# A change to a kernel

A Trainium2 kernel in Tile for eight cores. Each change is traced through the code before it is run; then its result is given, and at the end why.

## The inputs

From the reference program:

~~~python
kernel_name = 'mk_xattn_ffn_d2_seqx_r4_84fd2f'
~~~

The reference program's inputs, by name, type and shape, before any split over the cores:

~~~text
x: bfloat16 [8, 256, 256]
ctx_1024: bfloat16 [8, 256, 256]
L0_xattn_ifgate_w: bfloat16 [16, 768]
L0_xattn_ifgate_b: bfloat16 [16]
L0_xattn_outnorm_w: bfloat16 [256]
L0_ffn_w1: bfloat16 [1024, 256]
L0_ffn_b1: bfloat16 [1024]
L0_ffn_w2: bfloat16 [256, 1024]
L0_ffn_b2: bfloat16 [256]
L1_ffn_Wg: bfloat16 [256, 8]
L1_ffn_bg: bfloat16 [8]
L1_ffn_W1: bfloat16 [8, 256, 1024]
L1_ffn_b1: bfloat16 [8, 1024]
L1_ffn_W2: bfloat16 [8, 1024, 256]
L1_ffn_b2: bfloat16 [8, 256]
~~~

## The kernel

This version passes the check below. Parts that the changes do not touch are left out, as marked.

~~~python
import numpy as np
from contextlib import ExitStack
from concourse import bass, mybir
from concourse.masks import make_identity
F32 = mybir.dt.float32
BF = mybir.dt.bfloat16
H16 = mybir.dt.float16
ACT = mybir.ActivationFunctionType
OP = mybir.AluOpType
AX = mybir.AxisListType
MESH = ("core_a", "core_b", "hbm")
NEG = -30000.0
MAGIC = 1536.0
LOGF = float(np.log(np.float32(1.0 - 10 * 1e-8)))
SC = float(1.0 / np.sqrt(32.0))
LNEXP = "natural_log_exp_and_others"
def input_shard_spec():
    return {"x": (MESH, None, None), "ctx_1024": (MESH, None, None)}
def kernel(tc, ins, outs):
    nc = tc.nc
    V, S, T, G, Y = nc.vector, nc.scalar, nc.tensor, nc.gpsimd, nc.sync
    out = outs[0]
    with ExitStack() as es:
        cst = es.enter_context(tc.tile_pool(name="cst", bufs=1))
        wrk = es.enter_context(tc.tile_pool(name="wrk", bufs=1))
        rot = es.enter_context(tc.tile_pool(name="rot", bufs=2))
        psm = es.enter_context(tc.tile_pool(name="psm", bufs=6, space=bass.MemoryType.PSUM))
        psp = es.enter_context(tc.tile_pool(name="psp", bufs=2, space=bass.MemoryType.PSUM))
        def bank(dt=F32, pool=None):
            n = 512 if dt == F32 else 1024
            return (pool or psm).tile([128, n], dt, tag="b", name="bk")
        def pbank(dt=F32):
            return bank(dt, psp)
        def after(inst):
            return tc.issue_after(getattr(inst, "ins", inst))
        acl = S.preload_act_table_set(LNEXP)
        x_in = cst.tile([128, 2, 256], BF, name="x_in")
        cx = cst.tile([128, 2, 258], BF, name="cx")
        ifw = cst.tile([128, 768], BF, name="ifw")
        V.memset(ifw[:].bitcast(F32), 0.0)
        ifb = cst.tile([1, 16], BF, name="ifb")
        w1n = cst.tile([128, 8, 256], BF, name="w1n")
        rows = cst.tile([1, 2, 256], BF, name="rows")
        w2n = cst.tile([128, 2, 1024], BF, name="w2n")
        b1r = cst.tile([128, 1024], BF, name="b1r")
        wg = cst.tile([128, 2, 8], BF, name="wg")
        bg = cst.tile([1, 8], BF, name="bg")
        mb1 = cst.tile([128, 8, 8], BF, name="mb1")
        mb2 = cst.tile([128, 256], BF, name="mb2")
        W1 = cst.tile([128, 8, 2, 1024], BF, name="W1")
        W2 = cst.tile([128, 8, 8, 256], BF, name="W2")
# ... lines 52 to 64 left out
        ms.enter_context(tc.manual_schedule(engines={mybir.EngineType.PE, mybir.EngineType.Activation, mybir.EngineType.DVE, mybir.EngineType.Pool}))
        onesf = cst.tile([128, 128], F32, name="onesf")
        V.memset(onesf[:], 1.0)
        onesb = cst.tile([1, 128], BF, name="onesb")
        V.memset(onesb[:], 1.0)
        idf = cst.tile([128, 128], F32, name="idf")
        G.affine_select(out=idf[:], in_=onesf[:], pattern=[[-1, 128]], base=0, channel_multiplier=1,
                        compare_op=OP.is_equal, fill=0.0)
        idb = cst.tile([128, 128], BF, name="idb")
        V.tensor_copy(idb[:], idf[:])
        utri = cst.tile([128, 128], H16, name="utri")
        G.affine_select(out=utri[:], in_=onesf[:], pattern=[[1, 128]], base=0, channel_multiplier=-1,
                        compare_op=OP.is_ge, fill=0.0)
        def cbias(v, name):
            t = cst.tile([128, 1], F32, name=name)
            V.memset(t[:], v)
            return t
        e5 = cbias(1e-5, "e5")
        e10 = cbias(1e-10, "e10")
        one1 = cbias(1.0, "one1")
        mg15 = cbias(-15.0, "mg15")
        KS = float(np.sqrt(32e-6))
        ebd = cbias(5e-5 / SC * KS, "ebd")
        ebm = cbias(float(-np.log(SC)), "ebm")
        idh = cst.tile([128, 128], H16, name="idh")
        V.tensor_copy(idh[:], idf[:])
        onesh = cst.tile([128, 128], H16, name="onesh")
        V.tensor_copy(onesh[:], onesf[:])
        onesB = cst.tile([128, 128], BF, name="onesB")
        V.tensor_copy(onesB[:], onesf[:])
        nid = cst.tile([128, 128], H16, name="nid")
        V.tensor_scalar(out=nid[:], in0=idf[:], scalar1=-1.0, scalar2=None, op0=OP.mult)
        sel = cst.tile([128, 8], H16, name="sel")
        V.tensor_tensor(out=sel[:], in0=idh[:, 0:8], in1=idh[:, 64:72], op=OP.add)
        gspT = wrk.tile([128, 256], H16, name="gspT")
        G.memset(gspT[:].bitcast(F32), 0.0)
        Gt = wrk.tile([128, 256], H16, name="Gt")
        G.memset(Gt[:].bitcast(F32), 0.0)
        kZ = cst.tile([128, 8, 256], BF, name="kZ")
        G.memset(kZ[:].rearrange("p a b -> p (a b)").bitcast(F32), 0.0)
        mk = cst.tile([128, 256], H16, name="mk")
        G.memset(mk[:].bitcast(F32), 0.0)
        G.affine_select(out=mk[:], in_=mk[:], pattern=[[1, 256]], base=0, channel_multiplier=-1,
                        compare_op=OP.is_ge, fill=NEG)
        nbig = cst.tile([8, 256], F32, name="nbig")
        G.memset(nbig[:], -3e38)
        va = cst.tile([128, 2, 8, 33], BF, name="va")
        G.memset(va[:, :, :, 32:33], 1.0)
        G.tensor_copy(va[:, :, :, 0:32], cx[:, :, 0:256].rearrange("p n (h d) -> p n h d", h=8))
        iar = wrk.tile([128, 256], BF, name="iar")
# ... lines 115 to 118 left out
        gwb = wrk.tile([128, 2, 128], BF, name="gwb")
        G.memset(gwb[:].rearrange("p a b -> p (a b)").bitcast(F32), 0.0)
        dti = cst.tile([128, 256], F32, name="dti")
# ... lines 122 to 131 left out
        def small(nm, n=1, dt=F32):
            return wrk.tile([128, n], dt, name=nm)
        fq = []
        def fill(n=1):
            for _ in range(n):
                if fq:
                    fq.pop(0)()
        class N:
            pass
        def ternary(wn, nm_, dstv):
            fl = wn[:].rearrange("p a b -> p (a b)")
            o = N()
            o.be = cst.tile([128, 1], F32, name=nm_ + "be")
            o.ib = cst.tile([128, 1], F32, name=nm_ + "ib")
            def p1():
                o.ter = rot.tile([128, 2, 2048], BF, tag="ter", name="ter", bufs=1)
                ab_ = o.ter[:, 0]
                U16 = mybir.dt.uint16
                V.tensor_scalar(out=ab_.bitcast(U16), in0=fl.bitcast(U16), scalar1=0x7FFF, scalar2=None, op0=OP.bitwise_and)
                pt = pbank()
                for q in range(4):
                    T.matmul(pt[:], lhsT=onesB[:], rhs=ab_[:, q * 512:(q + 1) * 512], start=(q == 0), stop=(q == 3))
                jk = rot.tile([128, 512], BF, tag="jk", name="jk", bufs=1)
                S.activation(out=jk[:], in_=pt[:], func=ACT.Copy, accum_out=o.be[:])
            def p2():
                V.tensor_scalar(out=o.be[:], in0=o.be[:], scalar1=1.0 / 262144.0, scalar2=1e-5, op0=OP.mult, op1=OP.max)
                V.reciprocal(o.ib[:], o.be[:])
            def p3():
                V.tensor_scalar(out=o.ter[:, 0], in0=fl, scalar1=o.ib[:], scalar2=192.0, op0=OP.mult, op1=OP.add)
            def p4():
                V.tensor_scalar(out=o.ter[:, 1], in0=o.ter[:, 0], scalar1=193.0, scalar2=191.0, op0=OP.min, op1=OP.max)
            fq.extend([p1, p2, p3, p4])
            for q in range(4):
                def p5(q=q):
                    pt = pbank(BF)
                    for j in range(4):
                        T.transpose(pt[:, j * 128:(j + 1) * 128], o.ter[:, 1, dstv[0](q, j)], idb[:])
                    d = dstv[1](q)
                    if q % 2:
                        S.activation(out=d, in_=pt[:, 0:512], func=ACT.Copy, bias=-192.0)
                    else:
                        V.tensor_scalar(out=d, in0=pt[:, 0:512], scalar1=-192.0, scalar2=None, op0=OP.add)
                fq.append(p5)
            return o
        w1T = cst.tile([128, 2, 1024], BF, name="w1T")
        w2T = cst.tile([128, 8, 256], BF, name="w2T")
        gain = cst.tile([128, 256], F32, name="gain")
        b2b = cst.tile([128, 256], F32, name="b2b")
        def frows():
            pb = pbank()
            T.matmul(pb[:, :], lhsT=onesb[:], rhs=rows[:].rearrange("o a b -> o (a b)"), start=True, stop=True)
            S.activation(out=gain[:], in_=pb[:, 0:256], func=ACT.Identity, bias=one1[:])
            S.copy(b2b[:], pb[:, 256:512])
        def i1(q, j):
            k, f = q // 2, (q % 2) * 4 + j
            return slice(f * 256 + k * 128, f * 256 + k * 128 + 128)
        def i2(q, j):
            ft, dh = q * 2 + j // 2, j % 2
            return slice(dh * 1024 + ft * 128, dh * 1024 + ft * 128 + 128)
        t1 = ternary(w1n, "w1", (i1, lambda q: w1T[:, q // 2, (q % 2) * 512:(q % 2) * 512 + 512]))
        fq.append(frows)
        kf = cst.tile([128, 2, 256], BF, name="kf")
        dec = cst.tile([128, 256], F32, name="dec")
        cT = cst.tile([128, 2, 256], BF, name="cT")
        cTf = cT[:].rearrange("p a b -> p (a b)")
        pk = cst.tile([128, 512], F32, name="pk")
        def k1():
            V.tensor_scalar(out=pk[:], in0=cTf, scalar1=0.0, scalar2=None, op0=OP.max)
            S.activation(out=dec[:], in_=dti[:], func=ACT.Exp, scale=LOGF)
            S.activation(out=pk[:], in_=pk[:], func=ACT.Ln, bias=one1[:], scale=1.0)
            G.affine_select(out=dec[:], in_=dec[:], pattern=[[1, 256]], base=0, channel_multiplier=-1,
                            compare_op=OP.is_ge, fill=0.0)
        def k2():
            V.scalar_tensor_tensor(out=pk[:], in0=cTf, scalar=0.0, in1=pk[:], op0=OP.min, op1=OP.add)
            S.activation(out=kf[:].rearrange("p a b -> p (a b)"), in_=pk[:], func=ACT.Exp, scale=5.0)
        fq.extend([k1, k2])
        t2 = ternary(w2n, "w2", (i2, lambda q: w2T[:, q * 2:(q + 1) * 2, :].rearrange("p a b -> p (a b)")))
        mvA = wrk.tile([128, 2, 2], F32, name="mvA")
        stA = wrk.tile([128, 2, 6], F32, name="stA")
        xn = wrk.tile([128, 2, 256], BF, name="xnA")
# ... lines 212 to 215 left out
        rsA = small("rsA", 2)
        S.activation(out=rsA[:], in_=mvA[:, :, 1], func=ACT.Ln, bias=e5[:], scale=1.0)
        S.activation(out=rsA[:], in_=rsA[:], func=ACT.Exp, scale=-0.5)
        pw = pbank(BF)
        for k in range(6):
            T.transpose(pw[:, k * 128:(k + 1) * 128], ifw[:, k * 128:(k + 1) * 128], idb[:])
        ifT = cst.tile([128, 6, 16], BF, name="ifT")
        S.copy(ifT[:], pw[:, 0:768].rearrange("p (k g) -> p k g", k=6)[:, :, 0:16])
# ... lines 224 to 227 left out
        for t in range(2):
            V.tensor_scalar(out=xn[:, t, :], in0=x_in[:, t, :], scalar1=mvA[:, t, 0:1], scalar2=rsA[:, t:t + 1], op0=OP.subtract, op1=OP.mult)
        S.copy(cTf, pc[:, 0:512])
        pq = bank(BF)
        for t in range(2):
            for c in range(2):
                T.transpose(pq[:, c * 256 + t * 128:c * 256 + t * 128 + 128], xn[:, t, c * 128:(c + 1) * 128], idb[:])
        qT = wrk.tile([128, 2, 256], BF, name="qT")
        V.tensor_copy(qT[:].rearrange("p a b -> p (a b)"), pq[:, 0:512])
        pg = pbank()
        for t in range(2):
            sl = slice(t * 128, (t + 1) * 128)
            o = pg[:, t * 16:t * 16 + 16]
            T.matmul(o, lhsT=onesb[:], rhs=ifb[:], start=True, stop=False)
# ... lines 242 to 245 left out
        r = wrk.tile([128, 2, 16], F32, name="r")
        S.activation(out=r[:].rearrange("p a b -> p (a b)"), in_=pg[:, 0:32], func=ACT.Exp, scale=2.0 / 15.0)
        V.tensor_scalar(out=r[:], in0=r[:], scalar1=1.0, scalar2=None, op0=OP.add)
        V.reciprocal(r[:], r[:])
        ef = wrk.tile([128, 2, 8], F32, name="ef")
        S.activation(out=ef[:], in_=r[:, :, 8:16], func=ACT.Exp, scale=30.0, bias=mg15[:])
        L = wrk.tile([128, 2, 8], F32, name="L")
        S.activation(out=L[:], in_=ef[:], func=ACT.Ln, bias=one1[:], scale=1.0)
        ig = wrk.tile([128, 2, 8], F32, name="ig")
        V.tensor_scalar(out=ig[:], in0=r[:, :, 0:8], scalar1=-30.0, scalar2=15.0, op0=OP.mult, op1=OP.add)
        def kz(p, eng):
            src = pc[p * 32:p * 32 + 32, 0:512].rearrange("q (c s) -> q c s", c=2)
            dst = kZ[p * 32:p * 32 + 32].rearrange("q (c h) s -> q c h s", c=2)[:, :, p, :]
            (S.copy if eng is S else V.tensor_copy)(dst, src)
        kz(0, V)
        kz(1, S)
        Lh = wrk.tile([128, 2, 2, 8], H16, name="Lh")
        V.tensor_copy(Lh[:, 0], L[:])
        V.tensor_tensor(out=Lh[:, 1], in0=L[:], in1=Lh[:, 0], op=OP.subtract)
        kz(2, V)
        kz(3, S)
        pcs = pbank()
        for i in range(2):
            T.matmul(pcs[:, 0:8], lhsT=utri[:], rhs=Lh[:, i, 0, :], start=(i == 0), stop=(i == 1))
        for i in range(2):
            T.matmul(pcs[:, 8:16], lhsT=onesh[:], rhs=Lh[:, i, 0, :], start=(i == 0), stop=False)
        for i in range(2):
            T.matmul(pcs[:, 8:16], lhsT=utri[:], rhs=Lh[:, i, 1, :], start=False, stop=(i == 1))
        gs = wrk.tile([128, 2, 8], F32, name="gs")
        V.tensor_tensor(out=gs[:].rearrange("p a b -> p (a b)"), in0=ig[:].rearrange("p a b -> p (a b)"), in1=pcs[:, 0:16], op=OP.add)
        pgt = pbank()
        for t in range(2):
            T.transpose(pgt[0:8, t * 128:(t + 1) * 128], gs[:, t, :], idf[:])
        V.tensor_tensor_scan(out=Gt[0:8, :], data0=pgt[0:8, 0:256], data1=nbig[:], initial=-3e38, op0=OP.max, op1=OP.max)
        S.copy(gspT[0:8, :], pgt[0:8, 0:256])
        V.tensor_tensor(out=gspT[64:72, :], in0=pgt[0:8, 0:256], in1=gspT[0:8, :], op=OP.subtract)
        csb = wrk.tile([128, 2, 8], F32, name="csb")
        S.copy(csb[:].rearrange("p a b -> p (a b)"), pcs[:, 0:16])
        groups = [([0, 1], 0), ([2, 3], 0), ([4, 5], 0), ([6, 7], 0), ([0, 1, 2, 3], 1), ([4, 5, 6, 7], 1)]
        scs = []
        for gi, (heads, s) in enumerate(groups):
# ... lines 287 to 291 left out
            sc = wrk.tile([128, 512], BF, name=f"sc{gi}")
            if gi % 2 == 0:
                S.copy(sc[:], psc[:])
            else:
                V.tensor_copy(sc[:], psc[:])
            scs.append(sc)
        args = []
        for gi, (heads, s) in enumerate(groups):
            pa = bank()
            w = 256 if s == 0 else 128
            nh = len(heads)
            av = pa[:].rearrange("p (h w) -> p h w", w=w)
            T.matmul(av, lhsT=idh[:], rhs=mk[:, 0:w].unsqueeze(1).to_broadcast([128, nh, w]), start=True, stop=False)
            T.matmul(av, lhsT=gspT[:, s * 128:(s + 1) * 128],
                     rhs=sel[:, heads[0]:heads[-1] + 1].unsqueeze(2).to_broadcast([128, nh, w]), start=False, stop=False)
            args.append(av)
        sTs = []
        for gi, (heads, s) in enumerate(groups):
            w = 256 if s == 0 else 128
            for i, h in enumerate(heads):
                T.matmul(args[gi][:, i, :], lhsT=nid[:, h:h + 1].to_broadcast([128, 128]), rhs=Gt[:, 256 - w:256], start=False, stop=(i == len(heads) - 1))
            D = rot.tile([128, 512], BF, tag="D", name="D", bufs=3)
            S.activation(out=D[:], in_=args[gi].rearrange("p h w -> p (h w)"), func=ACT.Exp)
            sT = wrk.tile([128, len(heads), w], BF, name=f"sT{gi}")
            V.tensor_tensor(out=sT[:].rearrange("p a b -> p (a b)"), in0=scs[gi][:], in1=D[:], op=OP.mult)
            sTs.append(sT)
        pgn = pbank(H16)
        for t in range(2):
            T.transpose(pgn[:, t * 128:(t + 1) * 128], Gt[:, t * 128:(t + 1) * 128], idh[:])
        nm = wrk.tile([128, 2, 8], F32, name="nm")
        V.tensor_tensor(out=nm[:], in0=csb[:], in1=pgn[:, 0:256].rearrange("p (a b) -> p a b", a=2)[:, :, 0:8], op=OP.subtract)
        em = wrk.tile([128, 2, 8], F32, name="em")
        S.activation(out=em[:], in_=nm[:], func=ACT.Exp, bias=ebm[:], scale=1.0)
        fill(9)
        x1 = wrk.tile([128, 2, 256], F32, name="x1")
# ... lines 327 to 335 left out
        sq = wrk.tile([128, 2, 8, 32], F32, name="sqA")
        og = wrk.tile([128, 2, 8, 32], F32, name="ogA")
        d = wrk.tile([128, 2, 8], F32, name="dA")
        ss = wrk.tile([128, 2, 8], F32, name="ssA")
        for t in range(2):
            pv = pvs[t]
            S.activation(out=sq[:, t], in_=pv[:, :, 0:32], func=ACT.Square)
            V.scalar_tensor_tensor(out=d[:, t], in0=pv[:, :, 32], scalar=-1.0, in1=em[:, t, :], op0=OP.mult, op1=OP.max)
            V.tensor_tensor(out=d[:, t], in0=d[:, t], in1=pv[:, :, 32], op=OP.max)
        S.activation(out=d[:], in_=d[:], func=ACT.Square, scale=KS, bias=ebd[:])
        for t in range(2):
            V.tensor_reduce(out=ss[:, t], in_=sq[:, t], axis=AX.X, op=OP.add)
        V.tensor_tensor(out=ss[:], in0=ss[:], in1=d[:], op=OP.add)
        S.activation(out=ss[:], in_=ss[:], func=ACT.Ln, scale=1.0 / 32.0)
        S.activation(out=ss[:], in_=ss[:], func=ACT.Exp, scale=-0.5)
        for t in range(2):
            V.tensor_tensor(out=og[:, t], in0=pvs[t][:, :, 0:32], in1=gain[:].rearrange("p (h d) -> p h d", d=32), op=OP.mult)
        for t in range(2):
            V.tensor_tensor(out=og[:, t], in0=og[:, t], in1=ss[:, t].unsqueeze(2).to_broadcast([128, 8, 32]), op=OP.mult)
            V.tensor_tensor(out=x1[:, t, :], in0=og[:, t].rearrange("p h d -> p (h d)"), in1=x_in[:, t, :], op=OP.add)
        def stats2(x, nm):
            st = wrk.tile([128, 2, 6], F32, name=nm + "st")
            mv = wrk.tile([128, 2, 2], F32, name=nm + "mv")
            for t in range(2):
                V.bn_stats(out=st[:, t, :], in_=x[:, t, :])
            for t in range(2):
                V.bn_aggr(out=mv[:, t, :], in_=st[:, t, :])
            return mv
        x1b = wrk.tile([128, 2, 256], F32, name="x1b")
        xc = wrk.tile([128, 2, 256], F32, name="xc")
        MB, cB, kB, ab, iab, icB, lnB = (wrk.tile([128, 2], F32, name=n) for n in ("MB", "cB", "kB", "abB", "iab", "icB", "lnB"))
        q1 = wrk.tile([128, 2, 256], H16, name="q1")
        q1T = wrk.tile([128, 2, 2, 128], BF, name="q1T")
# ... lines 369 to 371 left out
        S.activation(out=lnB[:], in_=mv[:, :, 1], func=ACT.Ln, scale=1.0 + 1e-5, bias=e10[:])
        S.activation(out=icB[:], in_=lnB[:], func=ACT.Exp, scale=0.5)
        S.activation(out=cB[:], in_=lnB[:], func=ACT.Exp, scale=-0.5)
        gpre = S.preload_act_table_set("gelu_and_others") if False else None
        for t in range(2):
            V.tensor_scalar(out=xc[:, t, :], in0=x1[:, t, :], scalar1=mv[:, t, 0:1], scalar2=None, op0=OP.subtract)
        for t in range(2):
            V.tensor_reduce(out=MB[:, t:t + 1], in_=xc[:, t, :], axis=AX.X, op=OP.max, apply_absolute_value=True)
        V.tensor_scalar(out=MB[:], in0=MB[:], scalar1=1e-10, scalar2=1.0 / 127.0, op0=OP.max, op1=OP.mult)
# ... lines 381 to 383 left out
        V.scalar_tensor_tensor(out=iab[:], in0=kB[:], scalar=t1.ib[:], in1=icB[:], op0=OP.mult, op1=OP.mult)
        V.scalar_tensor_tensor(out=ab[:], in0=MB[:], scalar=t1.be[:], in1=cB[:], op0=OP.mult, op1=OP.mult)
        p1 = bank(H16)
# ... lines 387 to 395 left out
        V.tensor_tensor(out=iar[64:65, :], in0=pr[0:1, 0:256], in1=iar[0:1, :], op=OP.subtract)
        hh = wrk.tile([128, 2, 1024], F32, name="hh")
        am = wrk.tile([128, 2, 2], F32, name="am")
        sqa = wrk.tile([128, 2, 2], F32, name="sqa")
        phs = []
        for t in range(2):
            for n in range(2):
                ph = bank()
                for k in range(2):
                    T.matmul(ph[:], lhsT=q1T[:, t, k, :], rhs=w1T[:, k, n * 512:(n + 1) * 512], start=(k == 0), stop=False)
                phs.append(ph)
        for t in range(2):
            for n in range(2):
                T.matmul(phs[t * 2 + n][:], lhsT=iar[:, t * 128:(t + 1) * 128], rhs=b1r[:, n * 512:(n + 1) * 512], start=False, stop=True)
        for t in range(2):
            for n in range(2):
                hv = hh[:, t, n * 512:(n + 1) * 512]
                S.activation(out=hv, in_=phs[t * 2 + n][:], func=ACT.Gelu, scale=ab[:, t:t + 1])
                V.tensor_reduce(out=am[:, t, n:n + 1], in_=hv, axis=AX.X, op=OP.max, apply_absolute_value=True)
        M2, s2, c2, k2_, ab2 = (wrk.tile([128, 2], F32, name=n) for n in ("M2", "s2", "c2", "k2", "ab2"))
        q2 = wrk.tile([128, 2, 1024], H16, name="q2")
        x2 = wrk.tile([128, 2, 256], F32, name="x2")
        q2T = wrk.tile([128, 2, 8, 128], BF, name="q2T")
        fill(100)
        jkb = wrk.tile([128, 1024], BF, name="jkb")
        for t in range(2):
            S.activation(out=jkb[:], in_=hh[:, t, :], func=ACT.Square, accum_out=s2[:, t:t + 1])
        S.preload_act_table_set(LNEXP)
        S.activation(out=c2[:], in_=s2[:], func=ACT.Ln, scale=1.0 / 1024.0, bias=e5[:])
        S.activation(out=c2[:], in_=c2[:], func=ACT.Exp, scale=-0.5)
        V.tensor_tensor(out=M2[:], in0=am[:, :, 0], in1=am[:, :, 1], op=OP.max)
        V.tensor_scalar(out=M2[:], in0=M2[:], scalar1=float(1e-5 * np.sqrt(1e-5)), scalar2=1.0 / 127.0, op0=OP.max, op1=OP.mult)
        V.reciprocal(k2_[:], M2[:])
        p2s = []
        for t in range(2):
            V.tensor_scalar(out=q2[:, t], in0=hh[:, t], scalar1=k2_[:, t:t + 1], scalar2=MAGIC, op0=OP.mult, op1=OP.add)
            p2 = bank(H16)
            for j in range(8):
                T.transpose(p2[:, j * 128:(j + 1) * 128], q2[:, t, j * 128:(j + 1) * 128], idh[:])
            p2s.append(p2)
        for t in range(2):
            S.activation(out=q2T[:, t, 4:8].rearrange("p a b -> p (a b)"), in_=p2s[t][:, 512:1024], func=ACT.Copy, bias=-MAGIC)
            V.tensor_scalar(out=q2T[:, t, 0:4].rearrange("p a b -> p (a b)"), in0=p2s[t][:, 0:512], scalar1=-MAGIC, scalar2=None, op0=OP.add)
        V.scalar_tensor_tensor(out=ab2[:], in0=M2[:], scalar=t2.be[:], in1=c2[:], op0=OP.mult, op1=OP.mult)
        pys = []
        for t in range(2):
# ... lines 442 to 445 left out
        for t in range(2):
            V.scalar_tensor_tensor(out=x2[:, t, :], in0=pys[t][:, 0:256], scalar=ab2[:, t:t + 1], in1=x1b[:, t, :],
                                   op0=OP.mult, op1=OP.add)
        qf = wrk.tile([128, 2, 2, 128], BF, name="qf")
        rs_ = small("rsC", 2)
        x3 = wrk.tile([128, 2, 256], F32, name="x3")
        mv = stats2(x2, "C")
        S.activation(out=rs_[:], in_=mv[:, :, 1], func=ACT.Ln, bias=e5[:], scale=1.0)
        S.activation(out=rs_[:], in_=rs_[:], func=ACT.Exp, scale=-0.5)
        pp = wrk.tile([128, 2, 256], F32, name="pp")
        mm = wrk.tile([128, 2, 256], F32, name="mm")
        qn = wrk.tile([128, 2, 256], BF, name="qn")
# ... lines 458 to 465 left out
        for t in range(2):
# ... lines 467 to 469 left out
            if t == 0:
                V.tensor_copy(qf[:, t].rearrange("p a b -> p (a b)"), pqc[:, 0:256])
            else:
                S.copy(qf[:, t].rearrange("p a b -> p (a b)"), pqc[:, 0:256])
        p0s, C0s, pos = [], [], []
        for t in range(2):
# ... lines 476 to 479 left out
            C0 = wrk.tile([128, 256], BF, name=f"C0{t}")
# ... lines 481 to 486 left out
        for t in range(2):
            po = bank()
            for s in range(t + 1):
                T.matmul(po[:, 0:257], lhsT=C0s[t][:, s * 128:(s + 1) * 128], rhs=cx[:, s, 0:257], start=(s == 0), stop=(s == t))
            pos.append(po)
        rc = small("rc", 2)
        for t in range(2):
# ... lines 494 to 497 left out
        xT = wrk.tile([128, 2, 256], BF, name="xT")
        xTl = wrk.tile([128, 2, 256], BF, name="xTl")
        rsD = small("rsD", 2)
        xh = wrk.tile([128, 2, 256], BF, name="xh")
        xl = wrk.tile([128, 2, 256], BF, name="xl")
        xf = wrk.tile([128, 2, 256], F32, name="xf")
        mv = stats2(x3, "D")
        S.activation(out=rsD[:], in_=mv[:, :, 1], func=ACT.Ln, bias=e5[:], scale=1.0)
        S.activation(out=rsD[:], in_=rsD[:], func=ACT.Exp, scale=-0.5)
        for t in range(2):
            V.tensor_scalar(out=xh[:, t, :], in0=x3[:, t, :], scalar1=mv[:, t, 0:1], scalar2=rsD[:, t:t + 1], op0=OP.subtract, op1=OP.mult)
        for t in range(2):
            pqd = bank(BF)
# ... lines 511 to 513 left out
        mb1f = cst.tile([128, 8, 8], F32, name="mb1f")
        V.tensor_copy(mb1f[:], mb1[:])
        ob = wrk.tile([128, 2, 256], BF, name="ob")
        acc = wrk.tile([128, 2, 256], F32, name="acc")
        gw = wrk.tile([128, 2, 8], F32, name="gw")
        lg = wrk.tile([128, 2, 8], F32, name="lg")
        m8 = wrk.tile([128, 2, 8], F32, name="m8")
        df, th, wl = small("df", 2), small("thg", 2), small("wl", 2)
        ga = wrk.tile([128, 2, 8], F32, name="ga")
        gwT = wrk.tile([128, 256], BF, name="gwT")
        def gate1():
            for t in range(2):
                V.tensor_scalar(out=xf[:, t], in0=x3[:, t, :], scalar1=mv[:, t, 0:1], scalar2=rsD[:, t:t + 1], op0=OP.subtract, op1=OP.mult)
                V.tensor_tensor(out=xl[:, t, :], in0=xf[:, t], in1=xh[:, t, :], op=OP.subtract)
            pql = pbank(BF)
            for t in range(2):
                for k in range(2):
                    T.transpose(pql[:, k * 256 + t * 128:k * 256 + t * 128 + 128], xl[:, t, k * 128:(k + 1) * 128], idb[:])
            V.tensor_copy(xTl[:].rearrange("p a b -> p (a b)"), pql[:, 0:512])
        def gate2():
            pl = pbank()
            for t in range(2):
# ... lines 536 to 544 left out
            V.tensor_tensor(out=df[:], in0=m8[:, :, 0], in1=m8[:, :, 1], op=OP.subtract)
        def gate3():
            S.activation(out=th[:], in_=df[:], func=ACT.Tanh, scale=0.5)
            V.tensor_scalar(out=wl[:], in0=th[:], scalar1=-0.5, scalar2=0.5, op0=OP.mult, op1=OP.add)
            for t in range(2):
                V.tensor_scalar(out=ga[:, t, :], in0=lg[:, t, :], scalar1=m8[:, t, 0:1], scalar2=th[:, t:t + 1], op0=OP.is_ge, op1=OP.mult)
                V.tensor_scalar(out=gw[:, t, :], in0=lg[:, t, :], scalar1=m8[:, t, 1:2], scalar2=wl[:, t:t + 1], op0=OP.is_ge, op1=OP.mult)
            V.tensor_tensor(out=gw[:], in0=gw[:], in1=ga[:], op=OP.add)
            V.tensor_copy(gwb[:, :, 0:8], gw[:])
            pgw = pbank(BF)
            for t in range(2):
                T.transpose(pgw[:, t * 128:(t + 1) * 128], gwb[:, t, :], idb[:])
            V.tensor_copy(gwT[:], pgw[:, 0:256])
        def gate4():
            pbb = pbank()
            for t in range(2):
                T.matmul(pbb[:, t * 256:(t + 1) * 256], lhsT=gwT[:, t * 128:(t + 1) * 128], rhs=mb2[:], start=True, stop=True)
            V.tensor_tensor(out=acc[:].rearrange("p a b -> p (a b)"), in0=pbb[:], in1=x3[:].rearrange("p a b -> p (a b)"), op=OP.add)
        hTs = {}
        def up(e):
            hT = rot.tile([128, 8, 256], BF, tag="hT", name="hT", bufs=2)
            hTs[e] = hT
            wv = W1[:, e].rearrange("p n (q j) -> p n j q", j=8)
            for j2 in range(4):
# ... lines 569 to 573 left out
                for jj in range(2):
                    j = j2 * 2 + jj
                    S.activation(out=hT[:, j, :], in_=ph[:, jj * 256:(jj + 1) * 256], func=ACT.Gelu, bias=mb1f[:, e, j:j + 1], scale=1.0)
        def down(e):
            hT = hTs[e]
            py = pbank()
            for t in range(2):
                for j in range(8):
                    T.matmul(py[:, t * 256:(t + 1) * 256], lhsT=hT[:, j, t * 128:(t + 1) * 128], rhs=W2[:, e, j, :], start=(j == 0), stop=(j == 7))
            for t in range(2):
                dst = ob if e == 7 else acc
                V.scalar_tensor_tensor(out=dst[:, t, :], in0=py[:, t * 256:(t + 1) * 256], scalar=gw[:, t, e:e + 1], in1=acc[:, t, :],
                                       op0=OP.mult, op1=OP.add)
# ... lines 587 to 598 left out
        every = rot.tile([128, 8, 512], BF, tag="ter", name="every", bufs=1)
        obf = ob[:].rearrange("p a b -> p (a b)")
        with tc.collective(replica_groups=[list(range(8))], shared_outs=[every[:]], sems=1) as cc:
            (recv,) = cc.sems
            cc.remote_dma_broadcast_einops(every[:], obf, remote_sem=recv, repeat="R p f -> S p R f")
            cc.wait_inc(recv, 16, acquire=[every[:]])
# ... lines 605 to 608 left out
~~~

## The check

Each version is built for the chip and then run in the instruction-level simulator with its race detector on. The run must end, and the outputs must be finite and agree with the reference within bounds. A version can fail by a data race, a semaphore race, a deadlock, NaN or inf, wrong values, a read of memory that it has not written, or a refusal by the build. The simulator fills memory that was never written with NaN and refuses most reads of bytes that still belong to an earlier tile. Tile gives a tile its slot at its first write; tiles of one tag take their slots in the order in which the code first writes them, while other ready work may be reordered; a deadlock over slots is found when the kernel is built.

## Change 1, to the kernel above

~~~diff
--- before.py
+++ after.py
@@ -24,8 +24,13 @@
         cst = es.enter_context(tc.tile_pool(name="cst", bufs=1))
         wrk = es.enter_context(tc.tile_pool(name="wrk", bufs=1))
         rot = es.enter_context(tc.tile_pool(name="rot", bufs=2))
-        psm = es.enter_context(tc.tile_pool(name="psm", bufs=6, space=bass.MemoryType.PSUM))
+        psm = es.enter_context(tc.tile_pool(name="psm", bufs=5, space=bass.MemoryType.PSUM))
         psp = es.enter_context(tc.tile_pool(name="psp", bufs=2, space=bass.MemoryType.PSUM))
+        psw = es.enter_context(tc.tile_pool(name="psw", bufs=1, space=bass.MemoryType.PSUM))
+        pwarm = psw.tile([128, 512], F32, name="pwarm")
+        def warm(n):
+            for _ in range(n):
+                T.matmul(pwarm[:], lhsT=onesB[:], rhs=onesB[:, 0:1].to_broadcast([128, 512]), start=True, stop=True)
         def bank(dt=F32, pool=None):
             n = 512 if dt == F32 else 1024
             return (pool or psm).tile([128, n], dt, tag="b", name="bk")
@@ -131,47 +136,44 @@
             Y.dma_start(out=W2[:, e], in_=ins["L1_ffn_W2"][e].rearrange("(p j) d -> p j d", j=8))
         def small(nm, n=1, dt=F32):
             return wrk.tile([128, n], dt, name=nm)
-        fq = []
-        def fill(n=1):
-            for _ in range(n):
-                if fq:
-                    fq.pop(0)()
         class N:
             pass
-        def ternary(wn, nm_, dstv):
+        def ternary(wn, nm_, idx, dsts):
             fl = wn[:].rearrange("p a b -> p (a b)")
             o = N()
             o.be = cst.tile([128, 1], F32, name=nm_ + "be")
             o.ib = cst.tile([128, 1], F32, name=nm_ + "ib")
-            def p1():
+            cs = cst.tile([128, 1], F32, name=nm_ + "cs")
+            def absv():
+                U16 = mybir.dt.uint16
                 o.ter = rot.tile([128, 2, 2048], BF, tag="ter", name="ter", bufs=1)
-                ab_ = o.ter[:, 0]
-                U16 = mybir.dt.uint16
-                V.tensor_scalar(out=ab_.bitcast(U16), in0=fl.bitcast(U16), scalar1=0x7FFF, scalar2=None, op0=OP.bitwise_and)
-                pt = pbank()
-                for q in range(4):
-                    T.matmul(pt[:], lhsT=onesB[:], rhs=ab_[:, q * 512:(q + 1) * 512], start=(q == 0), stop=(q == 3))
-                jk = rot.tile([128, 512], BF, tag="jk", name="jk", bufs=1)
-                S.activation(out=jk[:], in_=pt[:], func=ACT.Copy, accum_out=o.be[:])
-            def p2():
-                V.tensor_scalar(out=o.be[:], in0=o.be[:], scalar1=1.0 / 262144.0, scalar2=1e-5, op0=OP.mult, op1=OP.max)
+                V.tensor_scalar(out=o.ter[:, 0].bitcast(U16), in0=fl.bitcast(U16), scalar1=0x7FFF, scalar2=None, op0=OP.bitwise_and)
+            def colsum():
+                o.pt = pbank()
+                for q in range(16):
+                    T.matmul(o.pt[:, 0:1], lhsT=o.ter[:, 0, q * 128:(q + 1) * 128], rhs=onesB[:, 0:1], start=(q == 0), stop=(q == 15))
+            def total(eng):
+                (S.copy if eng is S else V.tensor_copy)(cs[:], o.pt[:, 0:1])
+                T.matmul(o.pt[:, 1:2], lhsT=onesf[:], rhs=cs[:], start=True, stop=True)
+            def beta():
+                V.tensor_scalar(out=o.be[:], in0=o.pt[:, 1:2], scalar1=1.0 / 262144.0, scalar2=1e-5, op0=OP.mult, op1=OP.max)
                 V.reciprocal(o.ib[:], o.be[:])
-            def p3():
+            def rnd():
                 V.tensor_scalar(out=o.ter[:, 0], in0=fl, scalar1=o.ib[:], scalar2=192.0, op0=OP.mult, op1=OP.add)
-            def p4():
-                V.tensor_scalar(out=o.ter[:, 1], in0=o.ter[:, 0], scalar1=193.0, scalar2=191.0, op0=OP.min, op1=OP.max)
-            fq.extend([p1, p2, p3, p4])
-            for q in range(4):
-                def p5(q=q):
-                    pt = pbank(BF)
-                    for j in range(4):
-                        T.transpose(pt[:, j * 128:(j + 1) * 128], o.ter[:, 1, dstv[0](q, j)], idb[:])
-                    d = dstv[1](q)
-                    if q % 2:
-                        S.activation(out=d, in_=pt[:, 0:512], func=ACT.Copy, bias=-192.0)
-                    else:
-                        V.tensor_scalar(out=d, in0=pt[:, 0:512], scalar1=-192.0, scalar2=None, op0=OP.add)
-                fq.append(p5)
+            def clip(eng):
+                eng.tensor_scalar(out=o.ter[:, 1], in0=o.ter[:, 0], scalar1=193.0, scalar2=191.0, op0=OP.min, op1=OP.max)
+            def tr(q):
+                pt = pbank(BF)
+                for j in range(8):
+                    T.transpose(pt[:, j * 128:(j + 1) * 128], o.ter[:, 1, idx(q, j)], idb[:])
+                return pt
+            def ev(q, h, pt, eng):
+                d, src = dsts(q * 2 + h), pt[:, h * 512:(h + 1) * 512]
+                if eng is S:
+                    S.activation(out=d, in_=src, func=ACT.Copy, bias=-192.0)
+                else:
+                    V.tensor_scalar(out=d, in0=src, scalar1=-192.0, scalar2=None, op0=OP.add)
+            o.absv, o.colsum, o.total, o.beta, o.rnd, o.clip, o.tr, o.ev = absv, colsum, total, beta, rnd, clip, tr, ev
             return o
         w1T = cst.tile([128, 2, 1024], BF, name="w1T")
         w2T = cst.tile([128, 8, 256], BF, name="w2T")
@@ -182,30 +184,18 @@
             T.matmul(pb[:, :], lhsT=onesb[:], rhs=rows[:].rearrange("o a b -> o (a b)"), start=True, stop=True)
             S.activation(out=gain[:], in_=pb[:, 0:256], func=ACT.Identity, bias=one1[:])
             S.copy(b2b[:], pb[:, 256:512])
-        def i1(q, j):
-            k, f = q // 2, (q % 2) * 4 + j
+        def i1(k, f):
             return slice(f * 256 + k * 128, f * 256 + k * 128 + 128)
         def i2(q, j):
-            ft, dh = q * 2 + j // 2, j % 2
+            ft, dh = q * 4 + j // 2, j % 2
             return slice(dh * 1024 + ft * 128, dh * 1024 + ft * 128 + 128)
-        t1 = ternary(w1n, "w1", (i1, lambda q: w1T[:, q // 2, (q % 2) * 512:(q % 2) * 512 + 512]))
-        fq.append(frows)
+        t1 = ternary(w1n, "w1", i1, lambda q: w1T[:, q // 2, (q % 2) * 512:(q % 2) * 512 + 512])
+        t2 = ternary(w2n, "w2", i2, lambda q: w2T[:, q * 2:(q + 1) * 2, :].rearrange("p a b -> p (a b)"))
         kf = cst.tile([128, 2, 256], BF, name="kf")
         dec = cst.tile([128, 256], F32, name="dec")
         cT = cst.tile([128, 2, 256], BF, name="cT")
         cTf = cT[:].rearrange("p a b -> p (a b)")
         pk = cst.tile([128, 512], F32, name="pk")
-        def k1():
-            V.tensor_scalar(out=pk[:], in0=cTf, scalar1=0.0, scalar2=None, op0=OP.max)
-            S.activation(out=dec[:], in_=dti[:], func=ACT.Exp, scale=LOGF)
-            S.activation(out=pk[:], in_=pk[:], func=ACT.Ln, bias=one1[:], scale=1.0)
-            G.affine_select(out=dec[:], in_=dec[:], pattern=[[1, 256]], base=0, channel_multiplier=-1,
-                            compare_op=OP.is_ge, fill=0.0)
-        def k2():
-            V.scalar_tensor_tensor(out=pk[:], in0=cTf, scalar=0.0, in1=pk[:], op0=OP.min, op1=OP.add)
-            S.activation(out=kf[:].rearrange("p a b -> p (a b)"), in_=pk[:], func=ACT.Exp, scale=5.0)
-        fq.extend([k1, k2])
-        t2 = ternary(w2n, "w2", (i2, lambda q: w2T[:, q * 2:(q + 1) * 2, :].rearrange("p a b -> p (a b)")))
         mvA = wrk.tile([128, 2, 2], F32, name="mvA")
         stA = wrk.tile([128, 2, 6], F32, name="stA")
         xn = wrk.tile([128, 2, 256], BF, name="xnA")
@@ -216,6 +206,7 @@
         rsA = small("rsA", 2)
         S.activation(out=rsA[:], in_=mvA[:, :, 1], func=ACT.Ln, bias=e5[:], scale=1.0)
         S.activation(out=rsA[:], in_=rsA[:], func=ACT.Exp, scale=-0.5)
+        warm(3)
         pw = pbank(BF)
         for k in range(6):
             T.transpose(pw[:, k * 128:(k + 1) * 128], ifw[:, k * 128:(k + 1) * 128], idb[:])
@@ -228,12 +219,18 @@
         for t in range(2):
             V.tensor_scalar(out=xn[:, t, :], in0=x_in[:, t, :], scalar1=mvA[:, t, 0:1], scalar2=rsA[:, t:t + 1], op0=OP.subtract, op1=OP.mult)
         S.copy(cTf, pc[:, 0:512])
+        S.activation(out=dec[:], in_=dti[:], func=ACT.Exp, scale=LOGF)
+        G.affine_select(out=dec[:], in_=dec[:], pattern=[[1, 256]], base=0, channel_multiplier=-1,
+                        compare_op=OP.is_ge, fill=0.0)
+        warm(1)
         pq = bank(BF)
         for t in range(2):
             for c in range(2):
                 T.transpose(pq[:, c * 256 + t * 128:c * 256 + t * 128 + 128], xn[:, t, c * 128:(c + 1) * 128], idb[:])
         qT = wrk.tile([128, 2, 256], BF, name="qT")
         V.tensor_copy(qT[:].rearrange("p a b -> p (a b)"), pq[:, 0:512])
+        V.tensor_scalar(out=pk[:], in0=cTf, scalar1=0.0, scalar2=None, op0=OP.max)
+        t1.absv()
         pg = pbank()
         for t in range(2):
             sl = slice(t * 128, (t + 1) * 128)
@@ -245,6 +242,9 @@
                 T.matmul(o, lhsT=qT[:, c, sl], rhs=ifT[:, c, :], start=False, stop=(c == 1))
         r = wrk.tile([128, 2, 16], F32, name="r")
         S.activation(out=r[:].rearrange("p a b -> p (a b)"), in_=pg[:, 0:32], func=ACT.Exp, scale=2.0 / 15.0)
+        t1.colsum()
+        warm(4)
+        S.activation(out=pk[:], in_=pk[:], func=ACT.Ln, bias=one1[:], scale=1.0)
         V.tensor_scalar(out=r[:], in0=r[:], scalar1=1.0, scalar2=None, op0=OP.add)
         V.reciprocal(r[:], r[:])
         ef = wrk.tile([128, 2, 8], F32, name="ef")
@@ -257,6 +257,7 @@
             src = pc[p * 32:p * 32 + 32, 0:512].rearrange("q (c s) -> q c s", c=2)
             dst = kZ[p * 32:p * 32 + 32].rearrange("q (c h) s -> q c h s", c=2)[:, :, p, :]
             (S.copy if eng is S else V.tensor_copy)(dst, src)
+        t1.total(S)
         kz(0, V)
         kz(1, S)
         Lh = wrk.tile([128, 2, 2, 8], H16, name="Lh")
@@ -264,7 +265,7 @@
         V.tensor_tensor(out=Lh[:, 1], in0=L[:], in1=Lh[:, 0], op=OP.subtract)
         kz(2, V)
         kz(3, S)
-        pcs = pbank()
+        pcs = bank()
         for i in range(2):
             T.matmul(pcs[:, 0:8], lhsT=utri[:], rhs=Lh[:, i, 0, :], start=(i == 0), stop=(i == 1))
         for i in range(2):
@@ -273,12 +274,16 @@
             T.matmul(pcs[:, 8:16], lhsT=utri[:], rhs=Lh[:, i, 1, :], start=False, stop=(i == 1))
         gs = wrk.tile([128, 2, 8], F32, name="gs")
         V.tensor_tensor(out=gs[:].rearrange("p a b -> p (a b)"), in0=ig[:].rearrange("p a b -> p (a b)"), in1=pcs[:, 0:16], op=OP.add)
-        pgt = pbank()
+        pgt = bank()
         for t in range(2):
             T.transpose(pgt[0:8, t * 128:(t + 1) * 128], gs[:, t, :], idf[:])
+        V.scalar_tensor_tensor(out=pk[:], in0=cTf, scalar=0.0, in1=pk[:], op0=OP.min, op1=OP.add)
+        S.activation(out=kf[:].rearrange("p a b -> p (a b)"), in_=pk[:], func=ACT.Exp, scale=5.0)
+        warm(2)
         V.tensor_tensor_scan(out=Gt[0:8, :], data0=pgt[0:8, 0:256], data1=nbig[:], initial=-3e38, op0=OP.max, op1=OP.max)
         S.copy(gspT[0:8, :], pgt[0:8, 0:256])
         V.tensor_tensor(out=gspT[64:72, :], in0=pgt[0:8, 0:256], in1=gspT[0:8, :], op=OP.subtract)
+        t1.beta()
         csb = wrk.tile([128, 2, 8], F32, name="csb")
         S.copy(csb[:].rearrange("p a b -> p (a b)"), pcs[:, 0:16])
         groups = [([0, 1], 0), ([2, 3], 0), ([4, 5], 0), ([6, 7], 0), ([0, 1, 2, 3], 1), ([4, 5, 6, 7], 1)]
@@ -295,7 +300,11 @@
             else:
                 V.tensor_copy(sc[:], psc[:])
             scs.append(sc)
-        args = []
+        t1.rnd()
+        t1.clip(V)
+        t2.absv()
+        frows()
+        sTs = []
         for gi, (heads, s) in enumerate(groups):
             pa = bank()
             w = 256 if s == 0 else 128
@@ -304,17 +313,16 @@
             T.matmul(av, lhsT=idh[:], rhs=mk[:, 0:w].unsqueeze(1).to_broadcast([128, nh, w]), start=True, stop=False)
             T.matmul(av, lhsT=gspT[:, s * 128:(s + 1) * 128],
                      rhs=sel[:, heads[0]:heads[-1] + 1].unsqueeze(2).to_broadcast([128, nh, w]), start=False, stop=False)
-            args.append(av)
-        sTs = []
-        for gi, (heads, s) in enumerate(groups):
-            w = 256 if s == 0 else 128
             for i, h in enumerate(heads):
-                T.matmul(args[gi][:, i, :], lhsT=nid[:, h:h + 1].to_broadcast([128, 128]), rhs=Gt[:, 256 - w:256], start=False, stop=(i == len(heads) - 1))
+                T.matmul(av[:, i, :], lhsT=nid[:, h:h + 1].to_broadcast([128, 128]), rhs=Gt[:, 256 - w:256], start=False, stop=(i == len(heads) - 1))
             D = rot.tile([128, 512], BF, tag="D", name="D", bufs=3)
-            S.activation(out=D[:], in_=args[gi].rearrange("p h w -> p (h w)"), func=ACT.Exp)
+            S.activation(out=D[:], in_=pa[:], func=ACT.Exp)
             sT = wrk.tile([128, len(heads), w], BF, name=f"sT{gi}")
             V.tensor_tensor(out=sT[:].rearrange("p a b -> p (a b)"), in0=scs[gi][:], in1=D[:], op=OP.mult)
             sTs.append(sT)
+        t2.colsum()
+        t2.total(S)
+        t2.beta()
         pgn = pbank(H16)
         for t in range(2):
             T.transpose(pgn[:, t * 128:(t + 1) * 128], Gt[:, t * 128:(t + 1) * 128], idh[:])
@@ -322,7 +330,9 @@
         V.tensor_tensor(out=nm[:], in0=csb[:], in1=pgn[:, 0:256].rearrange("p (a b) -> p a b", a=2)[:, :, 0:8], op=OP.subtract)
         em = wrk.tile([128, 2, 8], F32, name="em")
         S.activation(out=em[:], in_=nm[:], func=ACT.Exp, bias=ebm[:], scale=1.0)
-        fill(9)
+        t2.rnd()
+        t2.clip(G)
+        wt = [t1.tr(0), t1.tr(1)]
         x1 = wrk.tile([128, 2, 256], F32, name="x1")
         pvs = []
         for t in range(2):
@@ -342,12 +352,20 @@
             S.activation(out=sq[:, t], in_=pv[:, :, 0:32], func=ACT.Square)
             V.scalar_tensor_tensor(out=d[:, t], in0=pv[:, :, 32], scalar=-1.0, in1=em[:, t, :], op0=OP.mult, op1=OP.max)
             V.tensor_tensor(out=d[:, t], in0=d[:, t], in1=pv[:, :, 32], op=OP.max)
+        t1.ev(0, 0, wt[0], S)
+        t1.ev(0, 1, wt[0], S)
         S.activation(out=d[:], in_=d[:], func=ACT.Square, scale=KS, bias=ebd[:])
+        t1.ev(1, 0, wt[1], S)
         for t in range(2):
             V.tensor_reduce(out=ss[:, t], in_=sq[:, t], axis=AX.X, op=OP.add)
         V.tensor_tensor(out=ss[:], in0=ss[:], in1=d[:], op=OP.add)
         S.activation(out=ss[:], in_=ss[:], func=ACT.Ln, scale=1.0 / 32.0)
         S.activation(out=ss[:], in_=ss[:], func=ACT.Exp, scale=-0.5)
+        t1.ev(1, 1, wt[1], S)
+        wt = [t2.tr(0), t2.tr(1)]
+        warm(4)
+        t2.ev(0, 0, wt[0], S)
+        t2.ev(0, 1, wt[0], S)
         for t in range(2):
             V.tensor_tensor(out=og[:, t], in0=pvs[t][:, :, 0:32], in1=gain[:].rearrange("p (h d) -> p h d", d=32), op=OP.mult)
         for t in range(2):
@@ -372,7 +390,10 @@
         S.activation(out=lnB[:], in_=mv[:, :, 1], func=ACT.Ln, scale=1.0 + 1e-5, bias=e10[:])
         S.activation(out=icB[:], in_=lnB[:], func=ACT.Exp, scale=0.5)
         S.activation(out=cB[:], in_=lnB[:], func=ACT.Exp, scale=-0.5)
-        gpre = S.preload_act_table_set("gelu_and_others") if False else None
+        t2.ev(1, 0, wt[1], S)
+        t2.ev(1, 1, wt[1], S)
+        S.preload_act_table_set("gelu_and_others")
+        warm(4)
         for t in range(2):
             V.tensor_scalar(out=xc[:, t, :], in0=x1[:, t, :], scalar1=mv[:, t, 0:1], scalar2=None, op0=OP.subtract)
         for t in range(2):
@@ -404,38 +425,58 @@
                 for k in range(2):
                     T.matmul(ph[:], lhsT=q1T[:, t, k, :], rhs=w1T[:, k, n * 512:(n + 1) * 512], start=(k == 0), stop=False)
                 phs.append(ph)
-        for t in range(2):
             for n in range(2):
                 T.matmul(phs[t * 2 + n][:], lhsT=iar[:, t * 128:(t + 1) * 128], rhs=b1r[:, n * 512:(n + 1) * 512], start=False, stop=True)
-        for t in range(2):
-            for n in range(2):
-                hv = hh[:, t, n * 512:(n + 1) * 512]
-                S.activation(out=hv, in_=phs[t * 2 + n][:], func=ACT.Gelu, scale=ab[:, t:t + 1])
-                V.tensor_reduce(out=am[:, t, n:n + 1], in_=hv, axis=AX.X, op=OP.max, apply_absolute_value=True)
+        warm(6)
         M2, s2, c2, k2_, ab2 = (wrk.tile([128, 2], F32, name=n) for n in ("M2", "s2", "c2", "k2", "ab2"))
         q2 = wrk.tile([128, 2, 1024], H16, name="q2")
         x2 = wrk.tile([128, 2, 256], F32, name="x2")
         q2T = wrk.tile([128, 2, 8, 128], BF, name="q2T")
-        fill(100)
         jkb = wrk.tile([128, 1024], BF, name="jkb")
+        C2 = float(1e-5 * np.sqrt(1e-5))
+        def amax(t, n):
+            V.tensor_reduce(out=am[:, t, n:n + 1], in_=hh[:, t, n * 512:(n + 1) * 512], axis=AX.X, op=OP.max, apply_absolute_value=True)
+        def mx(t, i):
+            c1 = slice(t, t + 1)
+            if i == 0:
+                V.tensor_tensor(out=M2[:, c1], in0=am[:, t, 0:1], in1=am[:, t, 1:2], op=OP.max)
+            elif i == 1:
+                V.tensor_scalar(out=M2[:, c1], in0=M2[:, c1], scalar1=C2, scalar2=1.0 / 127.0, op0=OP.max, op1=OP.mult)
+            else:
+                V.reciprocal(k2_[:, c1], M2[:, c1])
+        def quant(t):
+            V.tensor_scalar(out=q2[:, t], in0=hh[:, t], scalar1=k2_[:, t:t + 1], scalar2=MAGIC, op0=OP.mult, op1=OP.add)
+            p2 = bank(H16)
+            for j in range(8):
+                T.transpose(p2[:, j * 128:(j + 1) * 128], q2[:, t, j * 128:(j + 1) * 128], idh[:])
+            return p2
+        def qev(t, h, p2):
+            V.tensor_scalar(out=q2T[:, t, h * 4:h * 4 + 4].rearrange("p a b -> p (a b)"), in0=p2[:, h * 512:(h + 1) * 512], scalar1=-MAGIC, scalar2=None, op0=OP.add)
+        for t in range(2):
+            for n in range(2):
+                S.activation(out=hh[:, t, n * 512:(n + 1) * 512], in_=phs[t * 2 + n][:], func=ACT.Gelu, scale=ab[:, t:t + 1])
         for t in range(2):
             S.activation(out=jkb[:], in_=hh[:, t, :], func=ACT.Square, accum_out=s2[:, t:t + 1])
         S.preload_act_table_set(LNEXP)
         S.activation(out=c2[:], in_=s2[:], func=ACT.Ln, scale=1.0 / 1024.0, bias=e5[:])
         S.activation(out=c2[:], in_=c2[:], func=ACT.Exp, scale=-0.5)
-        V.tensor_tensor(out=M2[:], in0=am[:, :, 0], in1=am[:, :, 1], op=OP.max)
-        V.tensor_scalar(out=M2[:], in0=M2[:], scalar1=float(1e-5 * np.sqrt(1e-5)), scalar2=1.0 / 127.0, op0=OP.max, op1=OP.mult)
-        V.reciprocal(k2_[:], M2[:])
-        p2s = []
-        for t in range(2):
-            V.tensor_scalar(out=q2[:, t], in0=hh[:, t], scalar1=k2_[:, t:t + 1], scalar2=MAGIC, op0=OP.mult, op1=OP.add)
-            p2 = bank(H16)
-            for j in range(8):
-                T.transpose(p2[:, j * 128:(j + 1) * 128], q2[:, t, j * 128:(j + 1) * 128], idh[:])
-            p2s.append(p2)
-        for t in range(2):
-            S.activation(out=q2T[:, t, 4:8].rearrange("p a b -> p (a b)"), in_=p2s[t][:, 512:1024], func=ACT.Copy, bias=-MAGIC)
-            V.tensor_scalar(out=q2T[:, t, 0:4].rearrange("p a b -> p (a b)"), in0=p2s[t][:, 0:512], scalar1=-MAGIC, scalar2=None, op0=OP.add)
+        amax(0, 0)
+        amax(0, 1)
+        mx(0, 0)
+        amax(1, 0)
+        mx(0, 1)
+        mx(0, 2)
+        amax(1, 1)
+        p2a = quant(0)
+        mx(1, 0)
+        mx(1, 1)
+        mx(1, 2)
+        warm(2)
+        p2b = quant(1)
+        qev(0, 0, p2a)
+        qev(0, 1, p2a)
+        qev(1, 0, p2b)
+        qev(1, 1, p2b)
         V.scalar_tensor_tensor(out=ab2[:], in0=M2[:], scalar=t2.be[:], in1=c2[:], op0=OP.mult, op1=OP.mult)
         pys = []
         for t in range(2):
@@ -446,6 +487,7 @@
         for t in range(2):
             V.scalar_tensor_tensor(out=x2[:, t, :], in0=pys[t][:, 0:256], scalar=ab2[:, t:t + 1], in1=x1b[:, t, :],
                                    op0=OP.mult, op1=OP.add)
+        warm(4)
         qf = wrk.tile([128, 2, 2, 128], BF, name="qf")
         rs_ = small("rsC", 2)
         x3 = wrk.tile([128, 2, 256], F32, name="x3")
@@ -471,6 +513,7 @@
                 V.tensor_copy(qf[:, t].rearrange("p a b -> p (a b)"), pqc[:, 0:256])
             else:
                 S.copy(qf[:, t].rearrange("p a b -> p (a b)"), pqc[:, 0:256])
+        warm(2)
         p0s, C0s, pos = [], [], []
         for t in range(2):
             p0 = bank()
@@ -489,6 +532,7 @@
             for s in range(t + 1):
                 T.matmul(po[:, 0:257], lhsT=C0s[t][:, s * 128:(s + 1) * 128], rhs=cx[:, s, 0:257], start=(s == 0), stop=(s == t))
             pos.append(po)
+        warm(9)
         rc = small("rc", 2)
         for t in range(2):
             V.tensor_scalar(out=rc[:, t:t + 1], in0=pos[t][:, 256:257], scalar1=1e-8, scalar2=None, op0=OP.add)
@@ -504,6 +548,7 @@
         mv = stats2(x3, "D")
         S.activation(out=rsD[:], in_=mv[:, :, 1], func=ACT.Ln, bias=e5[:], scale=1.0)
         S.activation(out=rsD[:], in_=rsD[:], func=ACT.Exp, scale=-0.5)
+        S.preload_act_table_set("gelu_and_others")
         for t in range(2):
             V.tensor_scalar(out=xh[:, t, :], in0=x3[:, t, :], scalar1=mv[:, t, 0:1], scalar2=rsD[:, t:t + 1], op0=OP.subtract, op1=OP.mult)
         for t in range(2):
~~~

### Trace

1. Diff in order.
- Pools: `psm` goes from 6 to 5 bufs; new `psw` has 1 buf for `pwarm`; `warm(n)` issues n matmuls from `onesB`.
- `fq`/`fill` go. `ternary` is split into absv, colsum, total, beta, rnd, clip, tr, ev; tag "ter" keeps `bufs=1`; column sums use `o.pt` in `psp`; new `cs`.
- `i1`, `i2` and the eviction indices are reshaped; k1/k2 bodies become inline code on `pk`, `dec`, `kf`.
- `warm` calls, `t1.absv/colsum/total/beta` enter the gate section; `pcs`, `pgt` move from `psp` to `psm`.
- After the score copies: `t1.rnd`, `t1.clip(V)`, `t2.absv`, `frows`. The two args loops fuse into one.
- After that loop: `t2.colsum/total/beta`; after `em`: `t2.rnd`, `t2.clip(G)`, `t1.tr(0)`, `t1.tr(1)`.
- `t1.ev`, `t2.tr`, `t2.ev` enter the norm section; a gelu table preload is added.
- FFN: phs loops regrouped, Gelu then Square on S, per-t amax/mx/quant/qev on V. More `warm`, and another gelu preload.

2. PSUM space. 5 + 2 + 1 = 8 tiles, each of one 2 KiB bank (512 F32 or 1024 two-byte elements). The Trainium skill gives 8 banks per partition, so the sum fits exactly.

3. `warm`. Output `pwarm[:]` is [128, 512] F32, one bank; lhsT is `onesB[:]`, rhs a zero-step broadcast from SBUF. Writer: `V.tensor_copy(onesB[:], onesf[:])`, printed before `warm(3)`. Each matmul has `start=True, stop=True`, and nobody reads the bank, so its values reach nothing.

4. Are the new transposes put in the right places? For t1, `tr(q)` with j = 0..7 calls `i1(k=q, f=j)`: q=0, j=0 gives slice 0:128; j=5 gives 1280:1408; q=1, j=7 gives 1920:2048. `ev(q, h)` writes `dsts(q*2+h)`, for q=1, h=1 that is `w1T[:, 1, 512:1024]`, f = 4..7, which are columns 512:1024 of `pt`. For t2, q=1, h=1 holds j = 4..7, so ft = 6, 7 and dh = 0, 1; the destination is `w2T[:, 6:8, :]`. Both match.

5. Column sums. `colsum` runs 16 matmuls into `o.pt[:, 0:1]`, lhsT a 128-column piece, rhs `onesB[:, 0:1]`; `start` only at q=0. `total` copies column 0 to `cs`, then a matmul into column 1 with `start=True`. That clears bits over the bank, not data (the Trainium skill, PSUM page), and column 0 needs no further accumulation. The sum of `cs` over partitions by `onesf` gives the total on every partition; `beta` scales by 1/262144 as the removed p2 did. Values hold.

6. Inline k1/k2. `dec` is written by S and then masked by G. `pk` goes through max on V, Ln on S after `warm(4)`, then min/add on V, then Exp to `kf` on S. Each read follows its write on the printed page, and `cTf` is written by `S.copy(cTf, pc...)` before the first use.

7. Slots in `psp` early on: `pw`, `pg`, then t1's `o.pt`. `pw` is finished by `S.copy(ifT...)`, `pg` by the Exp into `r`, which is printed before `t1.colsum()`. A slot is therefore free without any later work; the pool of `pc` lies in left-out lines 224 to 227, so nothing is claimed about it.

8. The tag "ter". Every call of `absv` runs
`o.ter = rot.tile([128, 2, 2048], BF, tag="ter", name="ter", bufs=1)`.
So t1's tile and t2's tile share one slot of 8 KiB per partition; the `bufs=2` of the pool is overridden. Who uses t1's tile, and when?
- first write: `t1.absv()`, V, after `qT`.
- `t1.colsum()`, PE.
- `t1.rnd()` and `t1.clip(V)`, V, after the score copies.
- last readers: `wt = [t1.tr(0), t1.tr(1)]`, PE, 16 transposes of `o.ter[:, 1, idx(q, j)]`, printed after `t2.clip(G)`.

And t2's tile? Its first write is `t2.absv()`, V, printed straight after `t1.clip(V)`. At that point t1's 16 transposes have not been issued.

9. Can t2's first write proceed? The only slot belongs to t1's tile until all its accessors are done, the transposes on PE among them. So `t2.absv` on V waits for the last transpose of `t1.tr(1)`.

10. Can PE reach `t1.tr` first? `manual_schedule` names PE, Activation, DVE and Pool, so the printed order is the order on these queues. PE after the score matmuls has: frows, the six `pa` groups, `t2.colsum()`, `t2.total`'s matmul, the `pgn` transposes, then `t1.tr(0)`, `t1.tr(1)`. `t2.colsum` reads
`lhsT=o.ter[:, 0, q * 128:(q + 1) * 128]`
of t2's tile, which ahead of `t2.colsum` only `t2.absv` writes. Thus PE stands at `t2.colsum` for V, V stands at `t2.absv` for the slot, and the slot needs PE past `t2.colsum`. A closed cycle. V's own order tightens it: the six `sT` multiplies, `t2.beta` and `nm` also stand behind `t2.absv`.

11. Could something open the cycle? Moving `t1.tr` ahead on PE would, but the queue is in printed order. Giving t2 another slot would, but `bufs=1` forbids it and `every` uses the same tag with one buffer too. Even with free ordering, `t1.tr` depends only on `t1.clip` and `idb`, so the cycle rests on the manual order, which line `ms.enter_context(tc.manual_schedule(engines={mybir.EngineType.PE, ...` supplies. The removed code had no such cycle: `fq` ran p1 to p4 and the four p5 of t1 before p1 of t2, so t1's transposes were issued before t2's tile was first written.

12. Remaining places. The fused args loop holds one `pa` at a time: PE fills, S Exp releases; five slots suffice. `phs` holds four of five banks; `p2a` can take the fifth and `p2b` one freed by a Gelu, which stand ahead of everything on S that would need `p2b`. `t1.tr(0)` and `t1.tr(1)` fill both `psp` slots until the `t1.ev` calls; whether `pv` in lines 327 to 335 uses `psp` is not printed, so no claim. `clip(G)` reads and writes SBUF only, legal for GpSimd. In `mx`, `am[:, t, 0:1]` and `M2[:, c1]` are both [128, 1].

13. Weighing. Indices, sums and the bank total hold. The single certain fault is the "ter" slot: t2's tile is first written before t1's last readers are issued, with one slot and a fixed order on PE. No schedule allowed here avoids it. The build's slot allocation should find the cycle before any value is computed; a refusal for operands or space is not seen. An earlier-tile read would need t2's write to go ahead without the release, which the slot rule excludes. Forecast: a deadlock over the slot, reported at build.

Verdict before the run: it deadlocks (chance of passing: 4 in 100).

### Result

The version deadlocked.

~~~text
concourse.bass_interp.DeadlockException: Deadlock detected!
Tile ter_390 (needed by I-391, InstTensorScalarPtr from kernel.py::150) is waiting for a slot of tag 'ter' (without tag= or offset=, a tile's tag is its name) of pool 'rot' (bufs=1); all of that tag's slots are held by ter_273.
Tile D_428 (needed by I-429, InstActivation from kernel.py::319) is waiting for a slot of tag 'D' (without tag= or offset=, a tile's tag is its name) of pool 'rot' (bufs=3); all of that tag's slots are held by D_401, D_410, D_419.
If the tiles on a line above must be live at the same time, raise bufs= for their tag or give some of them another tag.
Core 0, ins I-404, InstTensorTensor from kernel.py::321 deadlocked waiting for instruction I-391, InstTensorScalarPtr from kernel.py::150 to start in instruction I-404
Core 0, ins I-413, InstTensorTensor from kernel.py::321 deadlocked waiting for instruction I-404, InstTensorTensor from kernel.py::321 to start in instruction I-413
Core 0, ins I-422, InstTensorTensor from kernel.py::321 deadlocked waiting for instruction I-413, InstTensorTensor from kernel.py::321 to start in instruction I-422
Core 0, ins I-431, InstTensorTensor from kernel.py::321 deadlocked waiting for instruction I-429, InstActivation from kernel.py::319 to complete in instruction I-431
Core 0, ins I-440, InstActivation from kernel.py::319 deadlocked waiting for instruction I-429, InstActivation from kernel.py::319 to start in instruction I-440
Core 0, ins I-442, InstTensorTensor from kernel.py::321 deadlocked waiting for instruction I-440, InstActivation from kernel.py::319 to complete in instruction I-442
Core 0, ins I-451, InstActivation from kernel.py::319 deadlocked waiting for instruction I-440, InstActivation from kernel.py::319 to start in instruction I-451
Core 0, ins I-453, InstTensorTensor from kernel.py::321 deadlocked w
~~~

## Trying a fix

Steps 8 to 10 found this: ter_390 is t2's tile, first written by `t2.absv()` as I-391, and ter_273 is t1's. The D_428 line and the visible waits follow from V's standstill at I-391; the message is cut after I-453.

~~~diff
--- before.py
+++ after.py
@@ -147,5 +147,5 @@
             def absv():
                 U16 = mybir.dt.uint16
-                o.ter = rot.tile([128, 2, 2048], BF, tag="ter", name="ter", bufs=1)
+                o.ter = (wrk if nm_ == "w2" else rot).tile([128, 2, 2048], BF, tag="hh" if nm_ == "w2" else "ter", name="ter", bufs=1)
                 V.tensor_scalar(out=o.ter[:, 0].bitcast(U16), in0=fl.bitcast(U16), scalar1=0x7FFF, scalar2=None, op0=OP.bitwise_and)
             def colsum():
~~~

t2's tile now takes the `hh` slot, 8192 bytes like its own size, so V passes `t2.absv()` and no space is added. `hh` is first written by Gelu, after both `t2.tr` calls on PE, so its wait closes no cycle. `every` follows t1's tile alone. The hidden risk is `psp`: `t1.tr(0)` and `t1.tr(1)` hold both slots until `t1.ev`, and a `pv` taken there in the left-out lines would deadlock. Chance of passing: 80 in 100.

The patched version passed the check.

The run confirms that with t2's tile off the `ter` tag the order holds, and that the `psp` risk in the forecast did not materialise; the patched version was not run on a chip. The patch cures the fault for the check and gives up no overlap: `hh`'s first write reads matmuls that stand behind both `t2.tr` calls on PE anyway. It leaves `every` on t1's tag, where no cycle shows.

## Why change 1 failed

The rule that decides is Tile's: a slot passes on only when every accessor of its tile is done, on whichever engine, and a manual schedule lets no engine that it names step past an instruction that waits. The message shows the slot and its holder; the PE half, `t2.colsum` ahead of t1's transposes, is read from the code.

The first printed kernel has the same `bufs=1`. What protected it was `fq`, which ran t1's p1 to p4 and its four p5 before t2's p1.

On a chip. The build stops while the instructions are being ordered, so no program exists and nothing reaches a chip.

The trace in hindsight. Steps 8 to 10 decided it and hold.

Step 12 is false in "holds one `pa` at a time": nothing makes PE wait for the Exp of a group before the next group's matmuls, and five `psm` slots allow up to five. Here Exp I-429 is the fourth group's, so the tiles of groups four to six can be live together, three at once. The verdict does not rest on it.

Step 11 is false in "`t1.tr` depends only on `t1.clip` and `idb`, so the cycle rests on the manual order". The transposes also need a slot for `pt = pbank(BF)`, and t2's `o.pt = pbank()` has the same tag and pool and stands earlier. Tiles of one tag are first written in code order, so `t1.tr` would stay behind `t2.colsum` even if other work could be reordered. The verdict holds either way.

Step 12 also passes over `D`, whose three slots the message reports, though only as a consequence. Step 7 and the remark on `pv` left the pools of `pc` and `pv` open. The pass of the patched version makes it likely that `pv` takes no `psp` slot behind `t1.tr`; it does not settle the pool of `pc`.

To carry over. When interleaving two users of a `bufs=1` tag under a manual schedule, check that every access to the first tile is issued, on its engine, ahead of the second tile's first write and of any instruction that waits, directly or through others, for that write.
